# A change to a kernel

A Trainium2 kernel in raw Bass. Each change is traced through the code before it is run; then its result is given, and at the end why.

## The inputs

From the reference program:

~~~python
kernel_name = 'mk_conv_attn_hybrid_d2_conv_nchw256_r4_1123e7'
~~~

The reference program's inputs, by name, type and shape:

~~~text
x: float32 [4, 64, 16, 16]
L0_conv_g: float32 [64]
L0_conv_w_qkv: float32 [384, 64]
L0_conv_w_out: float32 [64, 128]
L0_conv_b_out: float32 [64]
L1_attn_W_qkv: float32 [64, 192]
L1_attn_b_qkv: float32 [192]
L1_attn_W_out: float32 [64, 64]
L1_attn_b_out: float32 [64]
L1_ffn_Wg: float32 [64, 8]
L1_ffn_bg: float32 [8]
L1_ffn_W1: float32 [8, 64, 256]
L1_ffn_b1: float32 [8, 256]
L1_ffn_W2: float32 [8, 256, 64]
L1_ffn_b2: float32 [8, 64]
~~~

## The kernel

This version passes the check below. Parts that the changes do not touch are left out, as marked.

~~~python
from contextlib import ExitStack
import concourse.bass as bass
from concourse import mybir
F32 = mybir.dt.float32
F32R = mybir.dt.float32r
BF16 = mybir.dt.bfloat16
U32 = mybir.dt.uint32
ALU = mybir.AluOpType
ACT = mybir.ActivationFunctionType
AX = mybir.AxisListType
P = 128
MASKED = -1e30
def schedule(batches, lag):
    chain = [(step, layer) for layer in (0, 1) for step in ("norm", "project", "maxima", "probs", "out")]
    chain += [("norm", 2)]
    order = []
    for t in range(len(chain) + lag * (batches - 1)):
        for b in range(batches):
            if 0 <= t - lag * b < len(chain):
                step, layer = chain[t - lag * b]
                order.append((step, layer, b))
    return order
def hybrid_block(nc, x, g0, wqkv0, wout0, bout0, wqkv1, bqkv1, wout1, bout1, wg, bg, w1, b1, w2, b2, out):
    B, C, HH, WW = x.shape
    T = HH * WW
    H = 4
    D0 = wqkv0.shape[0] // 3 // H
    D1 = wqkv1.shape[1] // 3 // H
    E, _, F = w1.shape
    KT = T // P
    HP = H // 2
    FT = F // P
    NK = E * FT
    TT = B * T // P
    HALF = B * T // 2
    assert (B, C, T, H, D0, D1, E, F) == (4, 64, 256, 4, 32, 16, 8, 256)
    SCALE = (float(D0) ** -0.5, float(D1) ** -0.5)
    EPS = (1e-12, 1e-5, 1e-5)
    GN_EPS = 1e-5
    ORDER = schedule(B, 2)
    use, used = {}, [0] * 8
    def take(key, bank):
        use[key] = (bank, used[bank])
        used[bank] += 1
# ... lines 45 to 48 left out
    ring, turn = list(range(8)), 0
    for step, layer, b in ORDER:
        names = {
            "norm": ["mean", "var"] if layer else ["var"],
            "project": ["y0", "y1", "v"],
            "maxima": ["s0", "s1", "s2", "s3"],
            "probs": ["t0", "t1", "t2", "t3"],
            "out": ["pv", "o"],
        }[step]
        for name in names:
            take((name, layer, b), ring[turn % 8])
# ... lines 60 to 70 left out
    before = dict(zip(projections[1:], projections))
    with ExitStack() as ctx:
        def sb(name, shape, dt=F32):
            return ctx.enter_context(nc.sbuf_tensor(name, shape, dt))
        sems = {}
        def sem(name):
            if name not in sems:
                sems[name] = ctx.enter_context(nc.semaphore(name))
            return sems[name]
        bank = ctx.enter_context(nc.psum_tensor("bank", [P, 8, 512], F32))
        full = [sem(f"psum_full{i}") for i in range(8)]
        free = [sem(f"psum_free{i}") for i in range(8)]
        def ps(key, lo=0, hi=512, p0=0, p1=P):
            return bank[p0:p1, use[key][0], lo:hi]
        def claim(pe, key):
            k, n = use[key]
            if n:
                pe.wait_ge(free[k], n)
        def filled(eng, key):
            k, n = use[key]
            eng.wait_ge(full[k], n + 1)
        def read_out(eng, key):
            k, n = use[key]
            eng.wait_ge(free[k], n + 1)
        def full_of(key):
            return full[use[key][0]]
        def free_of(key):
            return free[use[key][0]]
        X = [sb(f"x{i}", [P, B, T]) for i in range(3)]
        dev = sb("dev", [P, B, T])
        sq = sb("sq", [P, 2, T])
        lnv = sb("lnv", [P, 2, T])
        rs = sb("rs", [P, 2, T])
        rs2 = sb("rs2", [P, 2, T])
        nw = sb("nw", [P, 2, T])
        xr = sb("xr", [P, 2, T])
        xm = sb("xm", [P, 2, T])
        X1 = sb("X1", [P, B, T], F32R)
        X2 = sb("X2", [P, B, T], F32R)
        yhi = sb("yhi", [P, 2, 512], F32R)
        Y = sb("Y", [P, B, 2, 512], F32R)
        V0 = sb("V0", [P, B, KT, P])
        V1 = sb("V1", [P, B, KT, H, 32])
        mx = sb("mx", [P, B, H, KT])
        diag = sb("diag", [P, B, H, KT, P], F32R)
        pr = sb("pr", [P, B, H * KT * T])
        rden = sb("rden", [P, 2, T])
        lden = sb("lden", [P, 2, T])
        dr = sb("dr", [P, 2, T])
        nr = sb("nr", [P, 2, T])
        att = sb("att", [P, 2, T])
        ident = sb("ident", [P, P])
        identb = sb("identb", [P, P], BF16)
        cmask = sb("cmask", [P, 2, P], BF16)
# ... lines 125 to 127 left out
        avg = sb("avg", [P, P])
        pair = sb("pair", [P, P])
        lows = sb("lows", [P, 3])
        eps = sb("eps", [P, 3])
# ... lines 132 to 134 left out
        st6 = sb("st6", [P, B, 6])
        mv = sb("mv", [P, B, 2])
        gmv = sb("gmv", [P, B, 2])
        gt = sb("gt", [P, 6, B])
# ... lines 139 to 147 left out
        bcol = sb("bcol", [P, 2])
        NW = 3 * C + E
# ... lines 150 to 152 left out
        w_qk = sb("w_qk", [P, 2, 2 * H, 4, D1], F32R)
        wo1t = sb("wo1t", [P, 2, C])
        w1_raw = sb("w1_raw", [P, E, F])
        w1_hi = sb("w1_hi", [P, E * F], F32R)
        w1_st = sb("w1_st", [P, E * F], F32R)
        w2_sb = sb("w2_sb", [P, NK, C])
        b1_raw = sb("b1_raw", [NK, P])
# ... lines 160 to 176 left out
        ld = {n: sem("ld_" + n) for n in ("x", "a", "g", "b", "c", "w1", "w2")}
# ... lines 178 to 183 left out
        prep_g = sem("prep_g")
        prep_a = sem("prep_a")
        S = {(n, l): sem(f"{n}{l}") for l in range(3) for n in
             ("dev", "sq", "lnv", "rs", "rs2", "nw", "xr", "xm", "X1", "X2")}
        S |= {(n, l): sem(f"{n}{l}") for l in range(2) for n in
              ("diag", "lden", "rden", "dr", "att")}
        S |= {n: sem(n) for n in ("yhi",)}
# ... lines 191 to 198 left out
        def f32(ap):
            return ap.bitcast(F32)
        xo = x.rearrange("b c h w -> c b (h w)")
        oo = out.rearrange("b c h w -> c b (h w)")
        @block.sync
        def _(sp):
            sp.dma_start(X[0][0:C, :, :], xo).then_inc(ld["x"], 16)
            sp.dma_start(wo0[0:C, :], wout0).then_inc(ld["g"], 16)
            sp.dma_start(wo0[C:P, :], wout0).then_inc(ld["g"], 16)
            sp.dma_start(b1_raw[:, :], b1.rearrange("e (j p) -> (e j) p", p=P)).then_inc(ld["g"], 16)
            for r in range(2):
                sp.dma_start(b2_raw[:, r, :], b2).then_inc(ld["g"], 16)
            sp.wait_ge(consts, 2)
            for p0 in (0, C):
                sp.dma_start(w_raw[p0:p0 + C, 0, 0:3 * C], wqkv1).then_inc(ld["c"], 16)
                sp.dma_start(w_raw[p0:p0 + C, 0, 3 * C:NW], wg).then_inc(ld["c"], 16)
                sp.dma_start(w_raw[p0:p0 + 1, 1, 0:3 * C], bqkv1.rearrange("(o c) -> o c", o=1)).then_inc(ld["c"], 16)
                sp.dma_start(w_raw[p0:p0 + 1, 1, 3 * C:NW], bg.rearrange("(o c) -> o c", o=1)).then_inc(ld["c"], 16)
            for l, b_ in ((0, bout0), (1, bout1)):
                for p0 in (0, C):
                    sp.dma_start(bcol[p0:p0 + C, l:l + 1], b_.rearrange("(c o) -> c o", o=1)).then_inc(ld["b"], 16)
            for h in range(H):
                for r in range(2):
                    sp.dma_start(wo1t[32 * h:32 * h + D1, r, :], wout1[D1 * h:D1 * h + D1, :]).then_inc(ld["b"], 16)
            for p0 in (0, C):
                sp.dma_start(w1_raw[p0:p0 + C, :, :], w1.rearrange("e c f -> c e f")).then_inc(ld["w1"], 16)
            sp.dma_start(w2_sb[:, :, :], w2.rearrange("e (j p) c -> p (e j) c", p=P)).then_inc(ld["w2"], 16)
            sp.wait_ge(result, 1)
            sp.dma_start(oo[:, 0:2, :], acc[0:C, :].rearrange("p (b t) -> p b t", b=2)).then_inc(stored, 16)
            sp.wait_ge(stored, 32)
        @block.gpsimd
        def _(pool):
# ... lines 231 to 251 left out
            def repeat_qk():
                pool.wait_ge(prep_v, 3)
                src = w_st[:, :, 0:2 * C].rearrange("p s (h d) -> p s h d", d=D1)
                for r in range(4):
                    nc.gpsimd.tensor_copy(w_qk[:, :, :, r, :], f32(src)).then_inc(prep_g, 1)
            raw = w1_raw[:, :, :].rearrange("p e f -> p (e f)")
            def split_w1(i):
                pool.wait_ge(ld["w1"], 32)
                q = E * F // 4
                c = slice(i * q, (i + 1) * q)
                if i == 0:
                    pool.wait_ge(cst, 4)
                nc.gpsimd.tensor_scalar(w1_hi[:, c], raw[:, c], lows[:, 0:1], None, ALU.mult).then_inc(prep_g, 1)
                pool.wait_ge(prep_g, 4 + 2 * i + 1)
                nc.gpsimd.tensor_tensor(w1_st[:, c], raw[:, c], f32(w1_hi[:, c]), ALU.add).then_inc(prep_g, 1)
            def norm(l, b):
                k = b % 2
                if l:
                    read_out(pool, ("mean", l, b))
                pool.wait_ge(S["rs", l], b + 1)
                nc.gpsimd.tensor_tensor(rs2[:, k, :], rs[:, k, :], rs[:, k, :], ALU.mult).then_inc(S["rs2", l], 1)
                nc.gpsimd.tensor_tensor(xr[:, k, :], dev[:, b, :], rs[:, k, :], ALU.mult).then_inc(S["xr", l], 1)
            def maxima(l, b):
                for u in range(4):
                    read_out(pool, (f"s{u}", l, b))
                    if l == 0:
                        which = [(u, 0), (u, 1)]
                    else:
                        which = [(u % 2, u // 2), (u % 2 + 2, u // 2)]
                    for h, q in which:
                        nc.gpsimd.tensor_scalar(diag[:, b, h, q, :], ident[:, :], mx[:, b, h, q:q + 1], -1.0,
                                                ALU.mult, ALU.mult).then_inc(S["diag", l], 1)
            n = 0
            for step, l, b in ORDER:
                if step == "norm":
                    norm(l, b)
                if step == "maxima":
                    maxima(l, b)
                    if (l, b) == (0, 0):
                        repeat_qk()
                if step == "out" and n < 4:
                    split_w1(n)
                    n += 1
            for e in range(E):
                read_out(pool, ("w", e))
                if e == 0:
                    x2 = X[2][:, :, :]
                    nc.gpsimd.tensor_tensor(acc[0:C, :], yw[0:C, 0, :], x2[0:C, 0:2, :].rearrange("p b t -> p (b t)"), ALU.add).then_inc(summed, 1)
                    pool.wait_ge(summed, 1)
                    nc.gpsimd.tensor_tensor(acc[C:P, :], yw[C:P, 0, :], x2[C:P, 2:4, :].rearrange("p b t -> p (b t)"), ALU.add).then_inc(summed, 1)
                elif e < E - 1:
                    pool.wait_ge(summed, e + 1)
                    nc.gpsimd.tensor_tensor(acc[:, :], acc[:, :], yw[:, e % 2, :], ALU.add).then_inc(summed, 1)
        @block.scalar
        def _(act):
            act.dma_start(X[0][C:P, :, :], xo).then_inc(ld["x"], 16)
            act.dma_start(wq0[:, :, :], wqkv0.rearrange("(t p) c -> p t c", p=P)).then_inc(ld["a"], 16)
            act.dma_start(grow[:, :], g0.partition_broadcast(P)).then_inc(ld["a"], 16)
            nc.scalar.preload_act_table_set("natural_log_exp_and_others")
            act.wait_ge(stats, 4)
            nc.scalar.activation(gt[:, 3, :], gt[:, 2, :], ACT.Ln).then_inc(gact, 1)
            act.wait_ge(gact, 1)
            nc.scalar.activation(gt[:, 3, :], gt[:, 3, :], ACT.Exp, scale=-0.5).then_inc(gact, 1)
            for h in range(H):
                filled(act, ("prep_m", h))
            nc.scalar.activation(m_hi[:, :, :], bank[:, 0:H, 0:P], ACT.Copy).then_inc(prep_a, 1)
            filled(act, "prep_t")
            nc.scalar.activation(v_hi[:, :], ps("prep_t", 0, P), ACT.Copy).then_inc(prep_a, 1)
            nc.scalar.activation(wo0t[:, :], ps("prep_t", P, 2 * P), ACT.Copy).then_inc(prep_a, 1)
            nc.scalar.activation(b1c[:, :], ps("prep_t", 2 * P, 2 * P + NK), ACT.Copy).then_inc(prep_a, 1)
            nc.scalar.activation(b2c[:, :], ps("prep_t", 3 * P, 3 * P + E), ACT.Copy).then_inc(prep_a, 1)
            def norm(l, b):
                k = b % 2
                n = b
                if l:
                    read_out(act, ("mean", l, b))
                else:
                    act.wait_ge(S["dev", 0], b + 1)
                nc.scalar.activation(sq[:, k, :], dev[:, b, :], ACT.Square).then_inc(S["sq", l], 1)
                filled(act, ("var", l, b))
                nc.scalar.activation(lnv[:, k, :], ps(("var", l, b), 0, T), ACT.Ln, bias=eps[:, l:l + 1]).then_inc(S["lnv", l], 1)
                act.wait_ge(S["lnv", l], b + 1)
                nc.scalar.activation(rs[:, k, :], lnv[:, k, :], ACT.Exp, scale=-0.5).then_inc(S["rs", l], 1)
                act.wait_ge(S["xm", l], b + 1)
                nc.scalar.activation(X1[:, b, :], xm[:, k, :], ACT.Copy, scale=-0.5).then_inc(S["X1", l], 1)
            def project(l, b):
                for u in range(2):
                    key = (f"y{u}", l, b)
                    filled(act, key)
                    if (l, b) in before:
                        read_out(act, (f"y{u}", *before[l, b]))
                    nc.scalar.activation(yhi[:, u, :], ps(key), ACT.Copy).then_inc(S["yhi"], 1)
                key = ("v", l, b)
                filled(act, key)
                if l == 0:
                    nc.scalar.activation(V0[:, b, :, :], ps(key, 0, KT * P).rearrange("p (k c) -> p k c", k=KT),
                                         ACT.Copy).then_inc(free_of(key), 1)
                else:
                    act.wait_ge(consts, 12)
                    for t in range(KT):
                        i = nc.scalar.activation(V1[:, b, t, :, 0:D1],
                                                 ps(key, t * C, t * C + C).rearrange("p (h d) -> p h d", h=H), ACT.Copy)
                    i.then_inc(free_of(key), 1)
            def probs(l, b):
                for u in range(4):
                    key = (f"t{u}", l, b)
                    filled(act, key)
                    c, n = (512 * u, 512) if l == 0 or u < 2 else (512 + T * u, T)
                    nc.scalar.activation(pr[:, b, c:c + n], ps(key, 0, n), ACT.Exp,
                                         scale=SCALE[l]).then_inc(free_of(key), 1)
            def out_(l, b):
                k = b % 2
                key = ("pv", l, b)
                filled(act, key)
                nc.scalar.activation(lden[:, k, :], ps(key, T, 2 * T), ACT.Ln).then_inc(S["lden", l], 1)
                act.wait_ge(S["lden", l], b + 1)
                nc.scalar.activation(rden[:, k, :], lden[:, k, :], ACT.Exp, scale=-1.0).then_inc(S["rden", l], 1)
            for step, l, b in ORDER:
                if step == "norm":
                    norm(l, b)
                if step == "project":
                    project(l, b)
                if step == "probs":
                    probs(l, b)
                if step == "out":
                    out_(l, b)
            def gelus(k):
                filled(act, ("h", k))
                if k >= 3:
                    e, j = divmod(k - 3, FT)
                    if j == FT - 1:
                        filled(act, ("y", e))
                    else:
                        act.wait_ge(hused, e + 1)
                nc.scalar.activation(hid[:, k % 3, :, :], bank[:, 2 * (k % 2):2 * (k % 2) + 2, :], ACT.Gelu,
                                     bias=b1c[:, k:k + 1]).then_inc(free_of(("h", k)), 1)
            def outputs(e):
                filled(act, ("y", e))
                if e >= 2:
                    read_out(act, ("w", e - 2))
                nc.scalar.activation(ye[:, e % 2, :], ps(("y", e)), ACT.Identity, bias=b2c[:, e:e + 1]).then_inc(free_of(("y", e)), 1)
# ... lines 393 to 407 left out
        def _(dve):
# ... lines 409 to 426 left out
            i.then_inc(cst, 1)
            dve.wait_ge(ld["x"], 32)
            for b in range(B):
                i = nc.vector.bn_stats(st6[:, b, :], X[0][:, b, :])
            i.then_inc(stats, 1)
            dve.wait_ge(stats, 1)
            for b in range(B):
# ... lines 434 to 468 left out
            def prep_layer1():
                dve.wait_ge(ld["c"], 8 * 16)
                nc.vector.tensor_copy(w_hi[:, :, :], w_raw[:, :, :]).then_inc(prep_v, 1)
                dve.wait_ge(prep_v, 2)
                nc.vector.scalar_tensor_tensor(w_st[:, :, :], f32(w_hi[:, :, :]), lows[:, 0:1], w_raw[:, :, :],
                                               ALU.mult, ALU.add).then_inc(prep_v, 1)
            def norm(l, b):
                k = b % 2
                if l == 0:
                    nc.vector.tensor_scalar(dev[:, b, :], X[0][:, b, :], gt[:, 0, b:b + 1], gt[:, 1, b:b + 1],
                                            ALU.mult, ALU.add).then_inc(S["dev", 0], 1)
                else:
                    key = ("mean", l, b)
                    filled(dve, key)
                    nc.vector.tensor_tensor(dev[:, b, :], X[l][:, b, :], ps(key, 0, T), ALU.subtract).then_inc(free_of(key), 1)
                dve.wait_ge(S["rs2", l], b + 1)
                nc.vector.scalar_tensor_tensor(nw[:, k, :], ps(("var", l, b), 0, T), EPS[l], rs2[:, k, :],
                                               ALU.add, ALU.mult).then_inc(free_of(("var", l, b)), 1)
                vk, vn = use["var", l, b]
                dve.wait_ge(free[vk], vn + 1)
                dve.wait_ge(S["xr", l], b + 1)
                nc.vector.scalar_tensor_tensor(xm[:, k, :], nw[:, k, :], -3.0, xr[:, k, :], ALU.add, ALU.mult).then_inc(S["xm", l], 1)
                dve.wait_ge(S["X1", l], b + 1)
                nc.vector.scalar_tensor_tensor(X2[:, b, :], xm[:, k, :], -0.5, f32(X1[:, b, :]),
                                               ALU.mult, ALU.subtract).then_inc(S["X2", l], 1)
            def project(l, b):
                for u in range(2):
                    key = (f"y{u}", l, b)
                    dve.wait_ge(S["yhi"], 2 * number[l, b] + u + 1)
                    low = lows[:, 0:1] if l == 0 else lows[:, 1 + u:2 + u]
                    nc.vector.scalar_tensor_tensor(Y[:, b, u, :], f32(yhi[:, u, :]), low, ps(key),
                                                   ALU.mult, ALU.add).then_inc(free_of(key), 1)
            def maxima(l, b):
                for u in range(4):
                    key = (f"s{u}", l, b)
                    filled(dve, key)
                    if l == 0:
                        o, i = mx[:, b, u, :], ps(key).rearrange("p (q t) -> p q t", q=KT)
                    else:
                        q, n = u // 2, P * (u // 2 + 1)
                        o = mx[:, b, :, q].rearrange("p (a r) -> p r a", r=2)[:, u % 2, :]
                        i = ps(key, 0, 2 * n).rearrange("p (h t) -> p h t", h=2)
                    nc.vector.tensor_reduce(o, i, AX.X, ALU.max).then_inc(free_of(key), 1)
            def out_(l, b):
                k = b % 2
                key = ("pv", l, b)
                filled(dve, key)
                dve.wait_ge(S["rden", l], b + 1)
                nc.vector.tensor_tensor(dr[:, k, :], ps(key, T, 2 * T), rden[:, k, :], ALU.mult).then_inc(S["dr", l], 1)
                nc.vector.tensor_tensor(nr[:, k, :], ps(key, 0, T), rden[:, k, :], ALU.mult).then_inc(free_of(key), 1)
                dve.wait_ge(S["dr", l], b + 1)
                read_out(dve, key)
                nc.vector.scalar_tensor_tensor(att[:, k, :], dr[:, k, :], 2.0, nr[:, k, :], ALU.subtract,
                                               ALU.mult).then_inc(S["att", l], 1)
                key = ("o", l, b)
                filled(dve, key)
                nc.vector.scalar_tensor_tensor(X[l + 1][:, b, :], X[l][:, b, :], bcol[:, l:l + 1], ps(key, 0, T),
                                               ALU.add, ALU.subtract).then_inc(free_of(key), 1)
            dve.wait_ge(ld["b"], 16 * (4 + 2 * H))
            first = True
            for step, l, b in ORDER:
                if step == "norm":
                    norm(l, b)
                if step == "project":
                    project(l, b)
                    if first:
                        prep_layer1()
                        first = False
                if step == "maxima":
                    maxima(l, b)
                if step == "out":
                    out_(l, b)
            filled(dve, "gate")
            nc.vector.tensor_copy(lg[:, :, :], ps("gate", 0, TT * E).rearrange("p (t e) -> p t e", e=E)).then_inc(free_of("gate"), 1)
            gk, gn = use["gate"]
            dve.wait_ge(free[gk], gn + 1)
            for t in range(TT):
                i = nc.vector.max(m8[:, t, :], lg[:, t, :])
# ... lines 547 to 586 left out
        def _(pe):
# ... lines 588 to 599 left out
            nc.tensor.transpose(ps("prep_t", 2 * P, 2 * P + NK), b1_raw[:, :], ident[0:NK, 0:NK])
            nc.tensor.transpose(ps("prep_t", 3 * P, 3 * P + E), b2_raw[:, :, :].rearrange("p r c -> p (r c)"),
                                ident[0:E, 0:E]).then_inc(full_of("prep_t"), 1)
            def norm(l, b):
                if l:
                    key = ("mean", l, b)
                    claim(pe, key)
                    read_out(pe, ("o", l - 1, b))
                    mm(ps(key, 0, T), avg[:, :], X[l][:, b, :], start=True, stop=True).then_inc(full_of(key), 1)
                key = ("var", l, b)
                claim(pe, key)
                pe.wait_ge(S["sq", l], b + 1)
                mm(ps(key, 0, T), avg[:, :], sq[:, b % 2, :], start=True, stop=True).then_inc(full_of(key), 1)
            def project(l, b):
                pe.wait_ge(S["X1", l], b + 1)
                pe.wait_ge(S["X2", l], b + 1)
                for u in range(2):
                    key = (f"y{u}", l, b)
                    claim(pe, key)
                    if b == 0 and l == 0:
                        for v in range(2):
                            pe.wait_ge(free_of(("prep_m", 2 * u + v)), 1)
                    elif b == 0:
                        pe.wait_ge(prep_g, 4)
                    for v in range(2):
                        o = ps(key, T * v, T * v + T)
                        if l == 0:
                            w = m_st[:, 2 * u + v, :]
                            mm(o, w, X1[:, b, :], start=True, stop=False)
                            i = mm(o, w, X2[:, b, :], start=False, stop=True)
                        else:
                            heads = slice(H * u + 2 * v, H * u + 2 * v + 2)
                            w, bias = (w_qk[:, s, heads, :, :].rearrange("p h r d -> p (h r d)") for s in range(2))
                            mm(o, w, X1[:, b, :], start=True, stop=False)
                            mm(o, w, X2[:, b, :], start=False, stop=False)
                            i = mm(o, bias, onesr[:, :], start=False, stop=True)
                    i.then_inc(full_of(key), 1)
                key = ("v", l, b)
                claim(pe, key)
                if l == 0 and b == 0:
                    pe.wait_ge(free_of("prep_t"), 1)
                for t in range(KT):
                    tok = slice(P * t, P * t + P)
                    if l == 0:
                        o = ps(key, P * t, P * t + P)
                        mm(o, X1[:, b, tok], v_st[:, :], start=True, stop=False)
                        i = mm(o, X2[:, b, tok], v_st[:, :], start=False, stop=True)
                    else:
                        o = ps(key, C * t, C * t + C)
                        mm(o, X1[:, b, tok], w_st[:, 0, 2 * C:3 * C], start=True, stop=False)
                        mm(o, X2[:, b, tok], w_st[:, 0, 2 * C:3 * C], start=False, stop=False)
                        i = mm(o, onesr[:, 0:P], w_st[:, 1, 2 * C:3 * C], start=False, stop=True)
                i.then_inc(full_of(key), 1)
            def q1(b, h, t0, t1):
                p = C * (h % 2)
                return Y[p:p + C, b, 0, T * (h // 2) + t0:T * (h // 2) + t1]
            def k1(b, h, t0, t1):
                p = C * (h % 2)
                return Y[p:p + C, b, 1, T * (h // 2) + t0:T * (h // 2) + t1]
            def maxima(l, b):
                if l == 0:
                    for h in range(H):
                        key = (f"s{h}", l, b)
                        claim(pe, key)
                        if h % 2 == 0:
                            read_out(pe, (f"y{h // 2}", l, b))
                        for q in range(KT):
                            c = T * (h % 2) + P * q
                            i = mm(ps(key, T * q, T * q + T), Y[:, b, h // 2, c:c + P], X1[:, b, :], start=True, stop=True)
                        i.then_inc(full_of(key), 1)
                    return
                read_out(pe, ("y0", l, b))
                read_out(pe, ("y1", l, b))
                for u in range(4):
                    key = (f"s{u}", l, b)
                    claim(pe, key)
                    q, n = u // 2, P * (u // 2 + 1)
                    for v in range(2):
                        h = u % 2 + 2 * v
                        mm(ps(key, n * v, n * v + n), q1(b, h, P * q, P * q + P), k1(b, h, 0, n), start=True, stop=False)
                        i = mm(ps(key, n * v + n - P, n * v + n), identb[:, :], cmask[:, 0, :], start=False, stop=True)
                    i.then_inc(full_of(key), 1)
            def probs(l, b):
                if l == 0:
                    for h in range(H):
                        key = (f"t{h}", l, b)
                        claim(pe, key)
                        pe.wait_ge(S["diag", l], 8 * b + 2 * h + 2)
                        y = Y[:, b, h // 2, T * (h % 2):T * (h % 2) + T]
                        for t in range(KT):
                            tok = slice(P * t, P * t + P)
                            o = ps(key, T * t, T * t + T)
                            mm(o, X1[:, b, tok], y, start=True, stop=False)
                            mm(o, X2[:, b, tok], y, start=False, stop=False)
                            i = mm(o, onesr[:, 0:P], diag[:, b, h, :, :].rearrange("p q c -> p (q c)"), start=False, stop=True)
                        i.then_inc(full_of(key), 1)
                    return
                for u in range(4):
                    key = (f"t{u}", l, b)
                    claim(pe, key)
                    pe.wait_ge(S["diag", l], 8 * b + (6, 8, 8, 8)[u])
                    k0 = P * (u // 2)
                    n = T - k0
                    for v in range(2):
                        h = u % 2 + 2 * v
                        o = ps(key, n * v, n * v + n)
                        mm(o, k1(b, h, k0, k0 + P), q1(b, h, k0, T), start=True, stop=False)
                        mm(ps(key, n * v, n * v + P), identb[:, :], cmask[:, 1, :], start=False, stop=False)
                        i = mm(o, onesr[:, 0:P], diag[:, b, h, u // 2:KT, :].rearrange("p q c -> p (q c)"), start=False, stop=True)
                    i.then_inc(full_of(key), 1)
            def out_(l, b):
                for u in range(4):
                    read_out(pe, (f"t{u}", l, b))
                read_out(pe, ("v", l, b))
                key = ("pv", l, b)
                claim(pe, key)
                for den in range(2):
                    for t in range(KT):
                        for h in range(H):
                            if l == 0:
                                w, p, q0 = V0[:, b, t, D0 * h:D0 * h + D0], pr[:, b, 512 * h + T * t:512 * h + T * t + T], 0
                            elif t == 0:
                                c = 512 * (h % 2) + T * (h // 2)
                                w, p, q0 = V1[:, b, t, h, :], pr[:, b, c:c + T], 0
                            else:
                                c = 1024 + T * (h % 2) + P * (h // 2)
                                w, p, q0 = V1[:, b, t, h, :], pr[:, b, c:c + P], P
                            if den:
                                w = onesf[:, :]
                            i = mm(ps(key, T * den + q0, T * den + T, 32 * h, 32 * h + 32), w, p,
                                   start=(t == 0), stop=(t == KT - 1))
                i.then_inc(full_of(key), 1)
                key = ("o", l, b)
                claim(pe, key)
                if b == 0 and l == 1:
                    pe.wait_ge(ld["b"], 16 * (4 + 2 * H))
                pe.wait_ge(S["att", l], b + 1)
                w = wo0t[:, :] if l == 0 else wo1t[:, :, :].rearrange("p r c -> p (r c)")
                mm(ps(key, 0, T), w, att[:, b % 2, :], start=True, stop=True).then_inc(full_of(key), 1)
            run = {"norm": norm, "project": project, "maxima": maxima, "probs": probs, "out": out_}
            for step, l, b in ORDER:
                run[step](l, b)
            pe.wait_ge(S["X2", 2], B)
            pe.wait_ge(prep_g, 12)
            def up(k):
                key = ("h", k)
                claim(pe, key)
                if k < 2:
                    pe.wait_ge(free[use[key][0] + 1], ring_used[use[key][0] + 1])
                for s in range(2):
                    w = w1_st[:, P * k:P * k + P]
                    o = bank[:, use[key][0] + s, :]
                    x1, x2 = (G[:, 2 * s:2 * s + 2, :].rearrange("p b t -> p (b t)") for G in (X1, X2))
                    mm(o, w, x1, start=True, stop=False)
                    i = mm(o, w, x2, start=False, stop=True)
                i.then_inc(full_of(key), 1)
            def down(k):
                e, j = divmod(k, FT)
                key = ("y", e)
                if j == 0:
                    claim(pe, key)
                read_out(pe, ("h", k))
                for s in range(2):
                    i = mm(ps(key, p0=C * s, p1=C * s + C), w2_sb[:, k, :], hid[:, k % 3, s, :],
                           start=(j == 0), stop=(j == FT - 1))
                i.then_inc(*((full_of(key), 1) if j == FT - 1 else (hused, 1)))
            def spread(e):
                key = ("w", e)
                claim(pe, key)
                if e == 0:
                    pe.wait_ge(free_of("gate_t"), use["gate_t"][1] + 1)
                w = sel[:, e, :, :].rearrange("p s c -> p (s c)")
                mm(ps(key), w, wT[:, 0, :], start=True, stop=False)
                mm(ps(key), w, wT[:, 1, :], start=False, stop=True).then_inc(full_of(key), 1)
# ... lines 774 to 797 left out
_INS = ['x', 'L0_conv_g', 'L0_conv_w_qkv', 'L0_conv_w_out', 'L0_conv_b_out', 'L1_attn_W_qkv', 'L1_attn_b_qkv',
        'L1_attn_W_out', 'L1_attn_b_out', 'L1_ffn_Wg', 'L1_ffn_bg', 'L1_ffn_W1', 'L1_ffn_b1', 'L1_ffn_W2', 'L1_ffn_b2']
_OUTS = [((4, 64, 16, 16), 'float32')]
def kernel(**inputs):
# ... lines 802 to 807 left out
    for name in _INS:
        a = _np.ascontiguousarray(inputs[name])
        arrays[f"in_{name}_dram"] = a
        args.append(nc.dram_tensor(f"in_{name}_dram", a.shape, _mybir.dt.from_np(a.dtype), kind="ExternalInput").ap())
    for i, (shape, dtype) in enumerate(_OUTS):
        dt = _mybir.dt.from_np(_np.dtype(dtype))
        args.append(nc.dram_tensor(f"out_{i}_dram", shape, dt, kind="ExternalOutput").ap())
# ... lines 815 to 818 left out
~~~

## The check

Each version is built for the chip and then run in the instruction-level simulator with its race detector on. The run must end, and the outputs must be finite and agree with the reference within bounds. A version can fail by a data race, a semaphore race, a deadlock, NaN or inf, wrong values, a read of memory that it has not written, or a refusal by the build. The simulator fills memory that was never written with NaN and refuses most reads of bytes that still belong to an earlier tile.

## Change 1, to the kernel above

~~~diff
--- before.py
+++ after.py
@@ -10,14 +10,16 @@
 AX = mybir.AxisListType
 P = 128
 MASKED = -1e30
-def schedule(batches, lag):
-    chain = [(step, layer) for layer in (0, 1) for step in ("norm", "project", "maxima", "probs", "out")]
-    chain += [("norm", 2)]
+OFFSETS = (0,1,1,2)
+def schedule(offsets):
+    norm = ("center", "scale", "newton", "split")
+    attention = ("project", "maxima", "probs", "values", "residual")
+    chain = [(step, layer) for layer in (0, 1) for step in norm + attention] + [(step, 2) for step in norm]
     order = []
-    for t in range(len(chain) + lag * (batches - 1)):
-        for b in range(batches):
-            if 0 <= t - lag * b < len(chain):
-                step, layer = chain[t - lag * b]
+    for t in range(len(chain) + max(offsets)):
+        for b, offset in enumerate(offsets):
+            if 0 <= t - offset < len(chain):
+                step, layer = chain[t - offset]
                 order.append((step, layer, b))
     return order
 def hybrid_block(nc, x, g0, wqkv0, wout0, bout0, wqkv1, bqkv1, wout1, bout1, wg, bg, w1, b1, w2, b2, out):
@@ -37,7 +39,7 @@
     SCALE = (float(D0) ** -0.5, float(D1) ** -0.5)
     EPS = (1e-12, 1e-5, 1e-5)
     GN_EPS = 1e-5
-    ORDER = schedule(B, 2)
+    ORDER = schedule(OFFSETS)
     use, used = {}, [0] * 8
     def take(key, bank):
         use[key] = (bank, used[bank])
@@ -49,11 +51,15 @@
     ring, turn = list(range(8)), 0
     for step, layer, b in ORDER:
         names = {
-            "norm": ["mean", "var"] if layer else ["var"],
+            "center": ["mean"] if layer else [],
+            "scale": ["var"],
+            "newton": [],
+            "split": [],
             "project": ["y0", "y1", "v"],
             "maxima": ["s0", "s1", "s2", "s3"],
             "probs": ["t0", "t1", "t2", "t3"],
-            "out": ["pv", "o"],
+            "values": ["pv"],
+            "residual": ["o"],
         }[step]
         for name in names:
             take((name, layer, b), ring[turn % 8])
@@ -96,15 +102,11 @@
             return full[use[key][0]]
         def free_of(key):
             return free[use[key][0]]
-        X = [sb(f"x{i}", [P, B, T]) for i in range(3)]
+        X = sb("x", [P, B, T])
         dev = sb("dev", [P, B, T])
-        sq = sb("sq", [P, 2, T])
-        lnv = sb("lnv", [P, 2, T])
-        rs = sb("rs", [P, 2, T])
-        rs2 = sb("rs2", [P, 2, T])
-        nw = sb("nw", [P, 2, T])
-        xr = sb("xr", [P, 2, T])
-        xm = sb("xm", [P, 2, T])
+        sq = sb("sq", [P, B, T])
+        rs2 = sb("rs2", [P, B, T])
+        xm = sb("xm", [P, B, T])
         X1 = sb("X1", [P, B, T], F32R)
         X2 = sb("X2", [P, B, T], F32R)
         yhi = sb("yhi", [P, 2, 512], F32R)
@@ -114,11 +116,9 @@
         mx = sb("mx", [P, B, H, KT])
         diag = sb("diag", [P, B, H, KT, P], F32R)
         pr = sb("pr", [P, B, H * KT * T])
-        rden = sb("rden", [P, 2, T])
-        lden = sb("lden", [P, 2, T])
-        dr = sb("dr", [P, 2, T])
-        nr = sb("nr", [P, 2, T])
-        att = sb("att", [P, 2, T])
+        rden = sb("rden", [P, B, T])
+        dr = sb("dr", [P, B, T])
+        att = sb("att", [P, B, T])
         ident = sb("ident", [P, P])
         identb = sb("identb", [P, P], BF16)
         cmask = sb("cmask", [P, 2, P], BF16)
@@ -153,7 +153,7 @@
         w_qk = sb("w_qk", [P, 2, 2 * H, 4, D1], F32R)
         wo1t = sb("wo1t", [P, 2, C])
         w1_raw = sb("w1_raw", [P, E, F])
-        w1_hi = sb("w1_hi", [P, E * F], F32R)
+        w1_hi = sb("w1_hi", [P, E * F // 4], F32R)
         w1_st = sb("w1_st", [P, E * F], F32R)
         w2_sb = sb("w2_sb", [P, NK, C])
         b1_raw = sb("b1_raw", [NK, P])
@@ -184,7 +184,7 @@
         prep_g = sem("prep_g")
         prep_a = sem("prep_a")
         S = {(n, l): sem(f"{n}{l}") for l in range(3) for n in
-             ("dev", "sq", "lnv", "rs", "rs2", "nw", "xr", "xm", "X1", "X2")}
+             ("dev", "sq", "lnv", "r0", "rs2", "xr", "xm", "X1", "X2")}
         S |= {(n, l): sem(f"{n}{l}") for l in range(2) for n in
               ("diag", "lden", "rden", "dr", "att")}
         S |= {n: sem(n) for n in ("yhi",)}
@@ -202,7 +202,7 @@
         oo = out.rearrange("b c h w -> c b (h w)")
         @block.sync
         def _(sp):
-            sp.dma_start(X[0][0:C, :, :], xo).then_inc(ld["x"], 16)
+            sp.dma_start(X[0:C, :, :], xo).then_inc(ld["x"], 16)
             sp.dma_start(wo0[0:C, :], wout0).then_inc(ld["g"], 16)
             sp.dma_start(wo0[C:P, :], wout0).then_inc(ld["g"], 16)
             sp.dma_start(b1_raw[:, :], b1.rearrange("e (j p) -> (e j) p", p=P)).then_inc(ld["g"], 16)
@@ -261,16 +261,16 @@
                 c = slice(i * q, (i + 1) * q)
                 if i == 0:
                     pool.wait_ge(cst, 4)
-                nc.gpsimd.tensor_scalar(w1_hi[:, c], raw[:, c], lows[:, 0:1], None, ALU.mult).then_inc(prep_g, 1)
+                else:
+                    pool.wait_ge(prep_g, 4 + 2 * i)
+                nc.gpsimd.tensor_scalar(w1_hi[:, :], raw[:, c], lows[:, 0:1], None, ALU.mult).then_inc(prep_g, 1)
                 pool.wait_ge(prep_g, 4 + 2 * i + 1)
-                nc.gpsimd.tensor_tensor(w1_st[:, c], raw[:, c], f32(w1_hi[:, c]), ALU.add).then_inc(prep_g, 1)
-            def norm(l, b):
-                k = b % 2
+                nc.gpsimd.tensor_tensor(w1_st[:, c], raw[:, c], f32(w1_hi[:, :]), ALU.add).then_inc(prep_g, 1)
+            def scale(l, b):
                 if l:
                     read_out(pool, ("mean", l, b))
-                pool.wait_ge(S["rs", l], b + 1)
-                nc.gpsimd.tensor_tensor(rs2[:, k, :], rs[:, k, :], rs[:, k, :], ALU.mult).then_inc(S["rs2", l], 1)
-                nc.gpsimd.tensor_tensor(xr[:, k, :], dev[:, b, :], rs[:, k, :], ALU.mult).then_inc(S["xr", l], 1)
+                pool.wait_ge(S["r0", l], b + 1)
+                nc.gpsimd.tensor_tensor(xm[:, b, :], dev[:, b, :], sq[:, b, :], ALU.mult).then_inc(S["xr", l], 1)
             def maxima(l, b):
                 for u in range(4):
                     read_out(pool, (f"s{u}", l, b))
@@ -283,19 +283,19 @@
                                                 ALU.mult, ALU.mult).then_inc(S["diag", l], 1)
             n = 0
             for step, l, b in ORDER:
-                if step == "norm":
-                    norm(l, b)
+                if step == "scale":
+                    scale(l, b)
                 if step == "maxima":
                     maxima(l, b)
                     if (l, b) == (0, 0):
                         repeat_qk()
-                if step == "out" and n < 4:
+                if step == "residual" and n < 4:
                     split_w1(n)
                     n += 1
             for e in range(E):
                 read_out(pool, ("w", e))
                 if e == 0:
-                    x2 = X[2][:, :, :]
+                    x2 = X[:, :, :]
                     nc.gpsimd.tensor_tensor(acc[0:C, :], yw[0:C, 0, :], x2[0:C, 0:2, :].rearrange("p b t -> p (b t)"), ALU.add).then_inc(summed, 1)
                     pool.wait_ge(summed, 1)
                     nc.gpsimd.tensor_tensor(acc[C:P, :], yw[C:P, 0, :], x2[C:P, 2:4, :].rearrange("p b t -> p (b t)"), ALU.add).then_inc(summed, 1)
@@ -304,7 +304,7 @@
                     nc.gpsimd.tensor_tensor(acc[:, :], acc[:, :], yw[:, e % 2, :], ALU.add).then_inc(summed, 1)
         @block.scalar
         def _(act):
-            act.dma_start(X[0][C:P, :, :], xo).then_inc(ld["x"], 16)
+            act.dma_start(X[C:P, :, :], xo).then_inc(ld["x"], 16)
             act.dma_start(wq0[:, :, :], wqkv0.rearrange("(t p) c -> p t c", p=P)).then_inc(ld["a"], 16)
             act.dma_start(grow[:, :], g0.partition_broadcast(P)).then_inc(ld["a"], 16)
             nc.scalar.preload_act_table_set("natural_log_exp_and_others")
@@ -320,20 +320,23 @@
             nc.scalar.activation(wo0t[:, :], ps("prep_t", P, 2 * P), ACT.Copy).then_inc(prep_a, 1)
             nc.scalar.activation(b1c[:, :], ps("prep_t", 2 * P, 2 * P + NK), ACT.Copy).then_inc(prep_a, 1)
             nc.scalar.activation(b2c[:, :], ps("prep_t", 3 * P, 3 * P + E), ACT.Copy).then_inc(prep_a, 1)
-            def norm(l, b):
-                k = b % 2
-                n = b
+            def center(l, b):
                 if l:
                     read_out(act, ("mean", l, b))
                 else:
                     act.wait_ge(S["dev", 0], b + 1)
-                nc.scalar.activation(sq[:, k, :], dev[:, b, :], ACT.Square).then_inc(S["sq", l], 1)
-                filled(act, ("var", l, b))
-                nc.scalar.activation(lnv[:, k, :], ps(("var", l, b), 0, T), ACT.Ln, bias=eps[:, l:l + 1]).then_inc(S["lnv", l], 1)
+                nc.scalar.activation(sq[:, b, :], dev[:, b, :], ACT.Square).then_inc(S["sq", l], 1)
+            def scale(l, b):
+                key = ("var", l, b)
+                filled(act, key)
+                nc.scalar.activation(sq[:, b, :], ps(key, 0, T), ACT.Ln, bias=eps[:, l:l + 1]).then_inc(S["lnv", l], 1)
                 act.wait_ge(S["lnv", l], b + 1)
-                nc.scalar.activation(rs[:, k, :], lnv[:, k, :], ACT.Exp, scale=-0.5).then_inc(S["rs", l], 1)
+                nc.scalar.activation(sq[:, b, :], sq[:, b, :], ACT.Exp, scale=-0.5).then_inc(S["r0", l], 1)
+                act.wait_ge(S["r0", l], b + 1)
+                nc.scalar.activation(rs2[:, b, :], sq[:, b, :], ACT.Square).then_inc(S["rs2", l], 1)
+            def newton(l, b):
                 act.wait_ge(S["xm", l], b + 1)
-                nc.scalar.activation(X1[:, b, :], xm[:, k, :], ACT.Copy, scale=-0.5).then_inc(S["X1", l], 1)
+                nc.scalar.activation(X1[:, b, :], xm[:, b, :], ACT.Copy, scale=-0.5).then_inc(S["X1", l], 1)
             def project(l, b):
                 for u in range(2):
                     key = (f"y{u}", l, b)
@@ -359,22 +362,17 @@
                     c, n = (512 * u, 512) if l == 0 or u < 2 else (512 + T * u, T)
                     nc.scalar.activation(pr[:, b, c:c + n], ps(key, 0, n), ACT.Exp,
                                          scale=SCALE[l]).then_inc(free_of(key), 1)
-            def out_(l, b):
-                k = b % 2
+            def values(l, b):
                 key = ("pv", l, b)
                 filled(act, key)
-                nc.scalar.activation(lden[:, k, :], ps(key, T, 2 * T), ACT.Ln).then_inc(S["lden", l], 1)
+                nc.scalar.activation(rden[:, b, :], ps(key, T, 2 * T), ACT.Ln).then_inc(S["lden", l], 1)
                 act.wait_ge(S["lden", l], b + 1)
-                nc.scalar.activation(rden[:, k, :], lden[:, k, :], ACT.Exp, scale=-1.0).then_inc(S["rden", l], 1)
+                nc.scalar.activation(rden[:, b, :], rden[:, b, :], ACT.Exp, scale=-1.0).then_inc(S["rden", l], 1)
+            run = {"center": center, "scale": scale, "newton": newton, "project": project, "probs": probs,
+                   "values": values}
             for step, l, b in ORDER:
-                if step == "norm":
-                    norm(l, b)
-                if step == "project":
-                    project(l, b)
-                if step == "probs":
-                    probs(l, b)
-                if step == "out":
-                    out_(l, b)
+                if step in run:
+                    run[step](l, b)
             def gelus(k):
                 filled(act, ("h", k))
                 if k >= 3:
@@ -427,7 +425,7 @@
             i.then_inc(cst, 1)
             dve.wait_ge(ld["x"], 32)
             for b in range(B):
-                i = nc.vector.bn_stats(st6[:, b, :], X[0][:, b, :])
+                i = nc.vector.bn_stats(st6[:, b, :], X[:, b, :])
             i.then_inc(stats, 1)
             dve.wait_ge(stats, 1)
             for b in range(B):
@@ -472,24 +470,25 @@
                 dve.wait_ge(prep_v, 2)
                 nc.vector.scalar_tensor_tensor(w_st[:, :, :], f32(w_hi[:, :, :]), lows[:, 0:1], w_raw[:, :, :],
                                                ALU.mult, ALU.add).then_inc(prep_v, 1)
-            def norm(l, b):
-                k = b % 2
+            def center(l, b):
                 if l == 0:
-                    nc.vector.tensor_scalar(dev[:, b, :], X[0][:, b, :], gt[:, 0, b:b + 1], gt[:, 1, b:b + 1],
+                    nc.vector.tensor_scalar(dev[:, b, :], X[:, b, :], gt[:, 0, b:b + 1], gt[:, 1, b:b + 1],
                                             ALU.mult, ALU.add).then_inc(S["dev", 0], 1)
                 else:
                     key = ("mean", l, b)
                     filled(dve, key)
-                    nc.vector.tensor_tensor(dev[:, b, :], X[l][:, b, :], ps(key, 0, T), ALU.subtract).then_inc(free_of(key), 1)
+                    nc.vector.tensor_tensor(dev[:, b, :], X[:, b, :], ps(key, 0, T), ALU.subtract).then_inc(free_of(key), 1)
+            def newton(l, b):
+                key = ("var", l, b)
                 dve.wait_ge(S["rs2", l], b + 1)
-                nc.vector.scalar_tensor_tensor(nw[:, k, :], ps(("var", l, b), 0, T), EPS[l], rs2[:, k, :],
-                                               ALU.add, ALU.mult).then_inc(free_of(("var", l, b)), 1)
-                vk, vn = use["var", l, b]
-                dve.wait_ge(free[vk], vn + 1)
+                nc.vector.scalar_tensor_tensor(rs2[:, b, :], ps(key, 0, T), EPS[l], rs2[:, b, :],
+                                               ALU.add, ALU.mult).then_inc(free_of(key), 1)
+                read_out(dve, key)
                 dve.wait_ge(S["xr", l], b + 1)
-                nc.vector.scalar_tensor_tensor(xm[:, k, :], nw[:, k, :], -3.0, xr[:, k, :], ALU.add, ALU.mult).then_inc(S["xm", l], 1)
+                nc.vector.scalar_tensor_tensor(xm[:, b, :], rs2[:, b, :], -3.0, xm[:, b, :], ALU.add, ALU.mult).then_inc(S["xm", l], 1)
+            def split(l, b):
                 dve.wait_ge(S["X1", l], b + 1)
-                nc.vector.scalar_tensor_tensor(X2[:, b, :], xm[:, k, :], -0.5, f32(X1[:, b, :]),
+                nc.vector.scalar_tensor_tensor(X2[:, b, :], xm[:, b, :], -0.5, f32(X1[:, b, :]),
                                                ALU.mult, ALU.subtract).then_inc(S["X2", l], 1)
             def project(l, b):
                 for u in range(2):
@@ -509,35 +508,29 @@
                         o = mx[:, b, :, q].rearrange("p (a r) -> p r a", r=2)[:, u % 2, :]
                         i = ps(key, 0, 2 * n).rearrange("p (h t) -> p h t", h=2)
                     nc.vector.tensor_reduce(o, i, AX.X, ALU.max).then_inc(free_of(key), 1)
-            def out_(l, b):
-                k = b % 2
+            def values(l, b):
                 key = ("pv", l, b)
-                filled(dve, key)
                 dve.wait_ge(S["rden", l], b + 1)
-                nc.vector.tensor_tensor(dr[:, k, :], ps(key, T, 2 * T), rden[:, k, :], ALU.mult).then_inc(S["dr", l], 1)
-                nc.vector.tensor_tensor(nr[:, k, :], ps(key, 0, T), rden[:, k, :], ALU.mult).then_inc(free_of(key), 1)
+                nc.vector.tensor_tensor(dr[:, b, :], ps(key, T, 2 * T), rden[:, b, :], ALU.mult).then_inc(S["dr", l], 1)
+                nc.vector.tensor_tensor(att[:, b, :], ps(key, 0, T), rden[:, b, :], ALU.mult).then_inc(free_of(key), 1)
                 dve.wait_ge(S["dr", l], b + 1)
                 read_out(dve, key)
-                nc.vector.scalar_tensor_tensor(att[:, k, :], dr[:, k, :], 2.0, nr[:, k, :], ALU.subtract,
+                nc.vector.scalar_tensor_tensor(att[:, b, :], dr[:, b, :], 2.0, att[:, b, :], ALU.subtract,
                                                ALU.mult).then_inc(S["att", l], 1)
+            def residual(l, b):
                 key = ("o", l, b)
                 filled(dve, key)
-                nc.vector.scalar_tensor_tensor(X[l + 1][:, b, :], X[l][:, b, :], bcol[:, l:l + 1], ps(key, 0, T),
+                if (l, b) == (0, 0):
+                    dve.wait_ge(ld["b"], 16 * (4 + 2 * H))
+                nc.vector.scalar_tensor_tensor(X[:, b, :], X[:, b, :], bcol[:, l:l + 1], ps(key, 0, T),
                                                ALU.add, ALU.subtract).then_inc(free_of(key), 1)
-            dve.wait_ge(ld["b"], 16 * (4 + 2 * H))
-            first = True
+            run = {"center": center, "newton": newton, "split": split, "project": project, "maxima": maxima,
+                   "values": values, "residual": residual}
             for step, l, b in ORDER:
-                if step == "norm":
-                    norm(l, b)
-                if step == "project":
-                    project(l, b)
-                    if first:
-                        prep_layer1()
-                        first = False
-                if step == "maxima":
-                    maxima(l, b)
-                if step == "out":
-                    out_(l, b)
+                if step in run:
+                    run[step](l, b)
+                if (step, l, b) == ("project", 0, 0):
+                    prep_layer1()
             filled(dve, "gate")
             nc.vector.tensor_copy(lg[:, :, :], ps("gate", 0, TT * E).rearrange("p (t e) -> p t e", e=E)).then_inc(free_of("gate"), 1)
             gk, gn = use["gate"]
@@ -600,16 +593,17 @@
             nc.tensor.transpose(ps("prep_t", 2 * P, 2 * P + NK), b1_raw[:, :], ident[0:NK, 0:NK])
             nc.tensor.transpose(ps("prep_t", 3 * P, 3 * P + E), b2_raw[:, :, :].rearrange("p r c -> p (r c)"),
                                 ident[0:E, 0:E]).then_inc(full_of("prep_t"), 1)
-            def norm(l, b):
+            def center(l, b):
                 if l:
                     key = ("mean", l, b)
                     claim(pe, key)
                     read_out(pe, ("o", l - 1, b))
-                    mm(ps(key, 0, T), avg[:, :], X[l][:, b, :], start=True, stop=True).then_inc(full_of(key), 1)
+                    mm(ps(key, 0, T), avg[:, :], X[:, b, :], start=True, stop=True).then_inc(full_of(key), 1)
+            def scale(l, b):
                 key = ("var", l, b)
                 claim(pe, key)
                 pe.wait_ge(S["sq", l], b + 1)
-                mm(ps(key, 0, T), avg[:, :], sq[:, b % 2, :], start=True, stop=True).then_inc(full_of(key), 1)
+                mm(ps(key, 0, T), avg[:, :], sq[:, b, :], start=True, stop=True).then_inc(full_of(key), 1)
             def project(l, b):
                 pe.wait_ge(S["X1", l], b + 1)
                 pe.wait_ge(S["X2", l], b + 1)
@@ -707,7 +701,7 @@
                         mm(ps(key, n * v, n * v + P), identb[:, :], cmask[:, 1, :], start=False, stop=False)
                         i = mm(o, onesr[:, 0:P], diag[:, b, h, u // 2:KT, :].rearrange("p q c -> p (q c)"), start=False, stop=True)
                     i.then_inc(full_of(key), 1)
-            def out_(l, b):
+            def values(l, b):
                 for u in range(4):
                     read_out(pe, (f"t{u}", l, b))
                 read_out(pe, ("v", l, b))
@@ -729,16 +723,19 @@
                             i = mm(ps(key, T * den + q0, T * den + T, 32 * h, 32 * h + 32), w, p,
                                    start=(t == 0), stop=(t == KT - 1))
                 i.then_inc(full_of(key), 1)
+            def residual(l, b):
                 key = ("o", l, b)
                 claim(pe, key)
                 if b == 0 and l == 1:
                     pe.wait_ge(ld["b"], 16 * (4 + 2 * H))
                 pe.wait_ge(S["att", l], b + 1)
                 w = wo0t[:, :] if l == 0 else wo1t[:, :, :].rearrange("p r c -> p (r c)")
-                mm(ps(key, 0, T), w, att[:, b % 2, :], start=True, stop=True).then_inc(full_of(key), 1)
-            run = {"norm": norm, "project": project, "maxima": maxima, "probs": probs, "out": out_}
+                mm(ps(key, 0, T), w, att[:, b, :], start=True, stop=True).then_inc(full_of(key), 1)
+            run = {"center": center, "scale": scale, "project": project, "maxima": maxima, "probs": probs,
+                   "values": values, "residual": residual}
             for step, l, b in ORDER:
-                run[step](l, b)
+                if step in run:
+                    run[step](l, b)
             pe.wait_ge(S["X2", 2], B)
             pe.wait_ge(prep_g, 12)
             def up(k):
~~~

### Trace

1. The hunks in order.
- `schedule`: four norm steps, `values` and `residual`, offsets (0,1,1,2).
- `names`: `center` takes a mean bank (layers 1, 2), `scale` a var bank, `values` pv, `residual` o.
- Buffers: one `X`; `sq`, `rs2`, `xm`, `rden`, `dr`, `att` indexed by `b`; `lnv`, `rs`, `nw`, `xr`, `lden`, `nr` removed. `w1_hi` shrinks to a quarter.
- Semaphores: `r0` replaces `rs`, `nw` is gone.
- Pool: `scale` writes `xm`; `split_w1` gains a wait.
- ACT: `center`, `scale` (now also squares into `rs2`), `newton`, `values`.
- DVE: split functions, in-place operands, `ld["b"]` wait moved, one `filled` removed.
- PE: functions split, `X[:, b, :]`, `sq[:, b, :]`.

2. Order of the counts. Chain index s runs 0 to 21; batch 0 executes s at t=s, batches 1 and 2 at s+1, batch 3 at s+2. Each (step, layer) is therefore reached in b order 0,1,2,3, so thresholds such as `S["xm", l], b + 1` and `8 * b + 2 * h + 2` match the increments. Projections run (0,0..3) at t=4,5,5,6, then (1,0..3) at t=13,14,14,15. The lines that build `number` and `before` are left out; `before = dict(zip(projections[1:], projections))` is printed.

3. Can the ring deadlock, since var is claimed in `scale` and freed only in `newton`, a later step? The takes:
- t=1: var0, bank 0. t=2: var1, var2, banks 1, 2. t=3: var3, bank 3.
- t=4: b0 y0,y1,v in 4,5,6.
- t=5: b0 s0..s3 in 7,0,1,2; b1 project in 3,4,5; b2 project in 6,7,0.
The claim of bank 3 needs var3, freed by DVE `newton` at t=4, an earlier step. Bank 7 for b2's y1 needs b0's s0, freed by DVE earlier in t=5.

4. A middle stretch. t=6: b0 probs 1-4, b1 maxima 5,6,7,0, b2 maxima 1-4, b3 project 5,6,7. t=7: b0 pv in 0, b1 probs 1-4, b2 probs 5,6,7,0, b3 maxima 1-4. Here b2's t3 reuses pv's bank in the same t. pv is freed by DVE `values(0,0)` after ACT `values(0,0)`; both stand before b2's work on their queues, and neither needs a later PE step. No cycle.

5. The layer joint and the end. t=8: o 5, pv 6, pv 7, b3 probs 0-3. t=9: mean 4, o 5, o 6, pv 7. t=10: var 0, mean 1, 2, o 3. t=11: var 4, 5, mean 6. t=12: var 7. t=13: project 0,1,2, where bank 0 needs var(1,0), freed at t=11. t=14: b0 maxima 3,4,5,6; banks 4, 5 were freed by `newton` at t=12. b1's y0 takes 7, freed by b3's `newton` at t=13. At t=19-21 the last vars take few banks. Every claim looks back to a step already earlier in ORDER, or to a same-step exchange PE→ACT→DVE. No deadlock from the ring.

6. Same-step exchanges. `center`: PE mean, DVE dev, ACT square. `scale`: PE waits `S["sq", l]`, ACT, Pool. `newton`: DVE waits `rs2`, `xr`, then ACT waits `xm`. `split`: DVE waits `X1`. Each engine keeps ORDER order, so these waits point backwards.

7. Single `X`: does `residual` overwrite bytes still being read? The write follows `filled(dve, ("o", l, b))`. That o matmul follows `S["att", l]`, which descends from pv, project, X1, xm and dev of the same (l, b); dev's semaphore or the mean's free count was waited on by ACT. PE's mean read completes before `full` of mean. `bn_stats` reads closed by `dve.wait_ge(stats, 1)`. The next `center` reads `X` after mean's full, and PE waited `read_out(pe, ("o", l - 1, b))` for it, so the same-engine read-after-write has a semaphore path; a wait or an explicit drain is needed, because the Trainium skill's Vector page says the DRAIN after every DVE op does not make one safe.

8. `sq` holds three things. Square is written; PE reads it; Ln overwrites it after `filled(act, key)` on var, so PE has finished. Exp in place follows `act.wait_ge(S["lnv", l], b + 1)`; Square into `rs2` follows `S["r0"]`. Pool reads `sq` for `xr`. The next layer's Square must follow that Pool read: ACT `newton` waits `xm`, which DVE issues after `dve.wait_ge(S["xr", l], b + 1)`. Ordered.

9. `rs2` and `xm`. DVE rewrites `rs2` in place after `S["rs2"]`, then `read_out(dve, key)` waits on that instruction's own increment before reading it. The `xm` rewrite follows `xr`. Next layer, Pool rewrites `xm` after `read_out(pool, ("mean", l, b))`; its chain passes PE's waits on `X1` and `X2`, so ACT's and DVE's reads are over. ACT's next `rs2` write follows `xm`. Full-tensor in-place operands overlap exactly. Layer 0's Pool read of `dev` has only `r0`, but ACT waited `S["dev", 0]` before the square that leads there.

10. `values` dropped `filled(dve, key)`. Could DVE read pv before PE ends? `S["rden", l]` is incremented by ACT's Exp, after Ln, after `filled(act, key)`. ACT's Ln read is complete too (`lden` wait), so no two engines are in that bank at once. Likewise for var: DVE reads it after `rs2`, later than the Ln read.

11. `rden`, `dr`, `att` per batch. `att` receives the numerator, and `read_out(dve, key)` covers it before the in-place combination. Layer 1's writes to `att` follow its pv, which lies behind layer 0's o of the same b on PE; PE also read `att` before that o became full.

12. `w1_hi` of 512 columns: q = 2048/4 = 512, shapes agree. `repeat_qk` leaves prep_g at 4 (t=5), before the first `residual` (t=8). i=0: multiply to 5, wait 5, add to 6. i=1: wait `4 + 2 * i` = 6, so the add that reads `w1_hi` has finished before the overwrite. i=3: wait 10, multiply 11, add 12. PE's `pe.wait_ge(prep_g, 12)` is met.

13. The moved `ld["b"]` wait guards `bcol`, whose printed DVE read is only in `residual`; (0,0) is the first residual. 4 + 8 transfers of 16 equal the threshold. `prep_layer1` still follows project (0,0).

14. Legality: GpSimd touches SBUF only; ACT and DVE may read PSUM, one PSUM tensor each. Ln, Exp, Square and Copy were all used already. The arithmetic is unchanged apart from rs² coming from ACT Square, for which the Trainium skill's ScalarE page gives a 1 ULP budget. SBUF use shrinks. Pool's tail reads `X[:, :, :]`, last written by `residual(1, b)`, behind `pe.wait_ge(S["X2", 2], B)` and the w banks. The left-out tail lines cannot be checked for an old `X[2]`; they are unchanged by the diff.

15. No fault was found. The riskiest new access is the in-place `xm`, written by Pool, then DVE, and reread by ACT and DVE; `dve.wait_ge(S["xr", l], b + 1)` with `read_out(pool, ("mean", l, b))` closes it. A pass is the forecast, the remaining risk lying in unseen lines.

Verdict before the run: it passes the check (chance of passing: 88 in 100).

### Result

The version passed the check.

## Why change 1 passed

A near version deadlocked:

~~~text
DeadlockException: Deadlock detected!
simulate(): machine quiescent with 29 timeline(s) still parked — deadlock:
  core 0 I-1442: parked on SemWait { wait: SyncWait { sync_type: semaphore, id: 115, ant_name: Some("psum_free7"), wait_mode: sem_ge_imm, wait_value: Some(6), wait_reg: None }, receive_overhead_ns: 29 }
  core 0 I-182: parked on SemWait { wait: SyncWait { sync_type: semaphore, id: 115, ant_name: Some("psum_free7"), wait_mode: sem_ge_imm, wait_value: Some(7), wait_reg: None }, receive_overhead_ns: 35 }
[cut]
~~~

From that version to this one:

~~~diff
--- before.py
+++ after.py
@@ -11,14 +11,14 @@
 P = 128
 MASKED = -1e30
-LAG = 3
-def schedule(batches, lag):
+OFFSETS = (0,1,1,2)
+def schedule(offsets):
     norm = ("center", "scale", "newton", "split")
     attention = ("project", "maxima", "probs", "values", "residual")
     chain = [(step, layer) for layer in (0, 1) for step in norm + attention] + [(step, 2) for step in norm]
     order = []
-    for t in range(len(chain) + lag * (batches - 1)):
-        for b in range(batches):
-            if 0 <= t - lag * b < len(chain):
-                step, layer = chain[t - lag * b]
+    for t in range(len(chain) + max(offsets)):
+        for b, offset in enumerate(offsets):
+            if 0 <= t - offset < len(chain):
+                step, layer = chain[t - offset]
                 order.append((step, layer, b))
     return order
@@ -40,5 +40,5 @@
     EPS = (1e-12, 1e-5, 1e-5)
     GN_EPS = 1e-5
-    ORDER = schedule(B, LAG)
+    ORDER = schedule(OFFSETS)
     use, used = {}, [0] * 8
     def take(key, bank):
~~~

The likeliest break was the PSUM ring: a bank holding a variance stays taken until DVE runs `newton`, one step after `scale`. What keeps it right is `OFFSETS = (0,1,1,2)` with `schedule(offsets)`.

The near version differs only in the order. With lag 3, hand counting (not run) puts var(1, 1) in bank 7 at t=13 and s3(1, 0) in bank 7 at t=14. In t=14 DVE issues `maxima` of batch 0 before `newton` of batch 1. DVE waits for s3 to be full, PE waits for the variance's free count, and only the later `newton` gives it. Counting bank 7 gives six earlier ring uses, so `claim` waits for 6 and Pool's `read_out` of s3 waits for 7. The message shows exactly `psum_free7` at 6 and 7. It names no engines, so the pairing is likely, and it assumes that the left-out preparation does not use bank 7.

Here layer 1's variances sit in banks 0, 4, 5, 7, and the last `newton` runs at t=13. Batch 0's maxima at t=14 take 3, 4, 5, 6, all released by earlier steps.

The rule comes from the code: in `ORDER`, the release must be queued before any wait that depends on the claim.

On a chip. No chip run of this version is shown, and a pass in the simulator leaves that open.

The trace in hindsight. The forecast was right. Steps 3 to 5 decided it, and step 3 asked the very question behind the near deadlock; their bank numbers recount correctly. Step 5 skipped t=15 to t=18: maxima take 1-4 and 5,6,7,0 at t=15; batch 0's pv takes 4 at t=16, and batch 2's t3 reuses 4 after it is freed. Those trips close the same way. Step 2 rested on the left-out lines that build `number`, and step 14 on the left-out tail for an old `X[2]`; the pass settles that tail for the build and the simulator.

To carry over. When a change reorders steps that share a ring of PSUM banks, list the bank of each claim by step and check that the instruction freeing its previous use stands, on its own engine's queue, before any instruction that waits for the new use.
